# Opening phase rescheduled: the per-block normalise work is split into separate apply and store items, input loads move to the ScalarE queue, and the interleaving with projections and maxima is reordered

A Trainium2 kernel in raw Bass, reviewed for correctness before it was run.

## The reference

~~~python
import numpy as np
import jax
import jax.numpy as jnp
def _softmax(x, axis=-1):
    return jax.nn.softmax(x, axis=axis)
def _gelu(x):
    return jax.nn.gelu(x, approximate=True)
def _silu(x):
    return jax.nn.silu(x)
def _sigmoid(x):
    return jax.nn.sigmoid(x)
def _layernorm(x, axis=-1, eps=1e-05):
    m = jnp.mean(x, axis=axis, keepdims=True)
    v = jnp.var(x, axis=axis, keepdims=True)
    return (x - m) / jnp.sqrt(v + eps)
def _scatter_add(tgt, idx, src, axis=0):
    return tgt.at[idx].add(src)
def _segment_sum(src, seg, n):
    return jax.ops.segment_sum(src, seg, n)
kernel_name = 'mk_seq_preln_d1_jaxref_r4_1837bf'
def setup_inputs(seed: int=0):
    np.random.seed(seed)
    _w = jnp.asarray
    def _L0_attn_setup():
        import jax, jax.numpy as jnp
        import numpy as np
        MAX_WAVELENGTH = 10000.0
        NEG_INF = -1000000000.0
        def apply_rope(x):
            S, D = (x.shape[1], x.shape[-1])
            inv_freq = 1.0 / MAX_WAVELENGTH ** (jnp.arange(0, D, 2, dtype=jnp.float32) / D)
            t = jnp.arange(S, dtype=jnp.float32)[:, None] * inv_freq[None, :]
            emb = jnp.concatenate([t, t], axis=-1)
            cos = jnp.cos(emb)[None, :, None, :].astype(x.dtype)
            sin = jnp.sin(emb)[None, :, None, :].astype(x.dtype)
            x1, x2 = jnp.split(x, 2, axis=-1)
            rotated = jnp.concatenate([-x2, x1], axis=-1)
            return x * cos + rotated * sin
        key = jax.random.key(seed)
        k1, k2, k3 = jax.random.split(key, 3)
        B, S, dim = (2, 512, 256)
        x = jax.random.normal(k1, (B, S, dim), dtype=jnp.float32)
        w_qkv = jax.random.normal(k2, (dim, 3 * dim), dtype=jnp.float32) * dim ** (-0.5)
        w_proj = jax.random.normal(k3, (dim, dim), dtype=jnp.float32) * dim ** (-0.5)
        b_proj = jnp.zeros((dim,), dtype=jnp.float32)
        return {'x': x, 'w_qkv': w_qkv, 'w_proj': w_proj, 'b_proj': b_proj}
    _L0_attn_in = _L0_attn_setup()
    def _L0_ffn_setup():
        import jax, jax.numpy as jnp
        import numpy as np
        INPUT_SIZE = 256
        OUTPUT_SIZE = 256
        key = jax.random.key(seed)
        kx, kt, kp, ktn, kpn = jax.random.split(key, 5)
        x = jax.random.normal(kx, (8, 512, INPUT_SIZE), dtype=jnp.float32)
        theta = jax.random.normal(kt, (INPUT_SIZE, OUTPUT_SIZE), dtype=jnp.float32) * 0.02
        phi = jax.random.normal(kp, (INPUT_SIZE, OUTPUT_SIZE), dtype=jnp.float32) * 0.02
        theta_noise = jax.random.normal(ktn, (INPUT_SIZE, OUTPUT_SIZE), dtype=jnp.float32) * 0.01
        phi_noise = jax.random.normal(kpn, (INPUT_SIZE, OUTPUT_SIZE), dtype=jnp.float32) * 0.01
        return {'x': x, 'theta': theta, 'phi': phi, 'theta_noise': theta_noise, 'phi_noise': phi_noise}
    _L0_ffn_in = _L0_ffn_setup()
    _d = {'L0_attn_x': _L0_attn_in['x'], 'L0_attn_w_qkv': _L0_attn_in['w_qkv'], 'L0_attn_w_proj': _L0_attn_in['w_proj'], 'L0_attn_b_proj': _L0_attn_in['b_proj'], 'L0_ffn_theta': _L0_ffn_in['theta'], 'L0_ffn_phi': _L0_ffn_in['phi'], 'L0_ffn_theta_noise': _L0_ffn_in['theta_noise'], 'L0_ffn_phi_noise': _L0_ffn_in['phi_noise']}
    _x0 = _d['L0_attn_x']
    _d['L0_attn_x'] = jax.random.normal(jax.random.fold_in(jax.random.key(seed), 1), (4, 2048, 256), dtype=_x0.dtype)
    del _x0
    return _d
def reference(L0_attn_x, L0_attn_w_qkv, L0_attn_w_proj, L0_attn_b_proj, L0_ffn_theta, L0_ffn_phi, L0_ffn_theta_noise, L0_ffn_phi_noise):
    def _L0_attn_ref(x, w_qkv, w_proj, b_proj):
        import jax, jax.numpy as jnp
        import numpy as np
        MAX_WAVELENGTH = 10000.0
        NEG_INF = -1000000000.0
        def apply_rope(x):
            S, D = (x.shape[1], x.shape[-1])
            inv_freq = 1.0 / MAX_WAVELENGTH ** (jnp.arange(0, D, 2, dtype=jnp.float32) / D)
            t = jnp.arange(S, dtype=jnp.float32)[:, None] * inv_freq[None, :]
            emb = jnp.concatenate([t, t], axis=-1)
            cos = jnp.cos(emb)[None, :, None, :].astype(x.dtype)
            sin = jnp.sin(emb)[None, :, None, :].astype(x.dtype)
            x1, x2 = jnp.split(x, 2, axis=-1)
            rotated = jnp.concatenate([-x2, x1], axis=-1)
            return x * cos + rotated * sin
        B, S, dim = x.shape
        heads = 16
        head_dim = dim // heads
        scale = head_dim ** (-0.5)
        qkv = x @ w_qkv
        qkv = qkv.reshape(B, S, 3, heads, head_dim)
        Q, K, V = (qkv[:, :, 0], qkv[:, :, 1], qkv[:, :, 2])
        Q = apply_rope(Q)
        K = apply_rope(K)
        attn = jnp.einsum('bqhd,bkhd->bhqk', Q, K) * scale
        causal = jnp.tril(jnp.ones((S, S), dtype=bool))[None, None]
        attn = jnp.where(causal, attn, jnp.asarray(NEG_INF, attn.dtype))
        attn = jax.nn.softmax(attn, axis=-1)
        out = jnp.einsum('bhqk,bkhd->bqhd', attn, V).reshape(B, S, dim)
        return out @ w_proj + b_proj
    def _L0_ffn_ref(x, theta, phi, theta_noise, phi_noise):
        import jax, jax.numpy as jnp
        import numpy as np
        INPUT_SIZE = 256
        OUTPUT_SIZE = 256
        real = jnp.einsum('bti,io->bto', x, jnp.cos(theta + theta_noise))
        imag = jnp.einsum('bti,io->bto', x, jnp.sin(phi + phi_noise))
        return jnp.sqrt(real * real + imag * imag)
    x = L0_attn_x
    x = x + _L0_attn_ref(_layernorm(x, axis=-1), L0_attn_w_qkv, L0_attn_w_proj, L0_attn_b_proj)
    x = x + _L0_ffn_ref(_layernorm(x, axis=-1), L0_ffn_theta, L0_ffn_phi, L0_ffn_theta_noise, L0_ffn_phi_noise)
    return x
_drawn_inputs = setup_inputs
def setup_inputs(seed=0):
    import zlib
    import numpy as np
    out = dict(_drawn_inputs(seed))
    spreads = {'L0_attn_b_proj': (0.0, 0.1)}
    factors = {'L0_ffn_theta': 8.0, 'L0_ffn_theta_noise': 8.0}
    for name, (base, spread) in spreads.items():
        noise = np.random.default_rng([zlib.crc32(name.encode()), seed]).standard_normal(out[name].shape)
        drawn = base * np.exp(spread * noise) if base else spread * noise
        out[name] = jnp.asarray(drawn.astype(out[name].dtype))
    for name, factor in factors.items():
        out[name] = (out[name] * factor).astype(out[name].dtype)
    return out
~~~

## The kernel before

This version passed the check below.

Parts that the change does not touch are left out, as marked.

~~~python
from contextlib import ExitStack
import numpy as np
import concourse.bass as bass
from concourse import mybir
from concourse.alu_op_type import AluOpType as ALU
ACT = mybir.ActivationFunctionType
AX = mybir.AxisListType
F32 = mybir.dt.float32
BF16 = mybir.dt.bfloat16
P = 128
BATCH, SEQ, DIM, HEADS = 4, 2048, 256, 16
HD = DIM // HEADS
HG = 4
GROUPS = HEADS // HG
UNITS = BATCH * GROUPS
KT = DIM // P
SPAN = 512
SPANS = SEQ // SPAN
SUB = SPAN // P
TILES = SEQ // P
BLOCKS = BATCH * SPANS
GF = HG * HD
VW = 32
EPS = 1e-5
PARTS = 6
SPLIT_ROWS = PARTS * HD
Q_SLOTS = [(0, 3, 1), (3, 6, 2), (4, 5, 1)]
K_SLOTS = [(2, 5, 1), (1, 6, 4), (0, 1, 1)]
MAX_ROWS = P - SPLIT_ROWS
NEG = -1e30
ROPE_OPS = 12
REDUCE_OPS = 10
def share(item):
    return 1.0 if item[4] < item[2] // SUB else (item[2] % SUB + 1) / SUB
def vector_us(item):
    return 0.07 + 0.53 * share(item) if item[0] == "max" else 0.0
def project(d, c):
    return [("qkv", d, c, 0), ("qkv", d, c, 1)] + [("rope", d, c, n) for n in range(ROPE_OPS)]
def maxima(t):
    return [("max", 1, SUB * t + j, h, c) for j in range(SUB) for h in range(HG) for c in range(t + 1)]
AHEAD = [((1, 2), 0.01, 0.17), ((1, 3), 0.20, 0.25), ((2, 0), 0.48, 0.24), ((2, 1), 0.74, 0.24)]
def preparation():
    timed, now = [], 0.0
    def lay(items):
        nonlocal now
        for i in items:
            timed.append((now, i))
            now += 1.0 if i in head else vector_us(i)
    head = [("trans", 1, j) for j in range(SUB)]
    lay(head)
    for t in range(SPANS):
        chunks = maxima(t)
        trans = [("trans", 1, SUB * (t + 1) + j) for j in range(SUB)] if t + 1 < SPANS else []
        rows = [("maxrows", 1, t - 1, 0), ("maxrows", 1, t - 1, 1)] if t else []
        for n, i in enumerate(chunks):
            lay([i])
            if n in (4, 7) and rows:
                lay([rows.pop(0)])
            if trans and (n + 1 - len(chunks) // 4) * 5 > (SUB + 1 - len(trans)) * (len(chunks) * 3 // 4):
                lay([trans.pop(0)])
        lay(trans)
    for (d, c), start, length in AHEAD:
        items = project(d, c)
        for n, i in enumerate(items):
            at = start + (length * (n + 1) / len(items) if i[0] == "rope" else 0.02 * n)
            timed.append((now * at, i))
    timed += [(0.0, LATE[0]), (0.01 * now, LATE[1])]
    return sorted(((at / now * FULL, i) for at, i in timed), key=lambda p: p[0])
FULL = 1.005
LATE = [("maxrows", 0, SPANS - 1, 0), ("maxrows", 0, SPANS - 1, 1)]
ITEMS = preparation()
STEPS = [(t, j) for t in range(SPANS) for j in range(SUB * (t + 1))]
NSTEP = len(STEPS)
DIAG = SUB * SPANS
PLACES = 5
def widths(step):
    t, j = STEPS[step]
    return max(0, P * (j - SUB * t))
def spread():
    out, n = [], 0
    for s in range(NSTEP):
        for place in range(PLACES):
            reached = s + (1.0 if place == PLACES - 1 else 0.15 * (place + 1))
            here = []
            while n < len(ITEMS) and ITEMS[n][0] <= reached / NSTEP:
                here.append(ITEMS[n][1])
                n += 1
            out.append(here)
    out[-1] += [i for _, i in ITEMS[n:]]
    return out
PLAN = spread()
for _t in range(SPANS - 1):
    PLAN[PLACES * (STEPS.index((_t, SUB * (_t + 1) - 1)) + 1) + 4].append(("turn", 0, _t))
PLAN[-1].append(("turn", 0, SPANS - 1))
SEGMENT = [i for place in PLAN for i in place]
def opening():
    norm = [("stats", 0, 0)]
    for n in range(BLOCKS):
        norm += [("stats", 0, n + 1)] if n + 1 < BLOCKS else []
        norm += [("apply", 0, n)]
    norm += [("angles", 0)]
    def more(count):
        taken = norm[:count]
        del norm[:count]
        return taken
    items = more(8) + project(1, 0) + more(4) + project(1, 1) + more(8)
    items += [("trans", 1, j) for j in range(SUB)]
    rows = []
    for t, (d, c) in enumerate(((1, 2), (1, 3), (2, 0), (2, 1))):
        chunks = maxima(t)
        items += project(d, c)
        trans = [("trans", 1, SUB * (t + 1) + j) for j in range(SUB)] if t + 1 < SPANS else []
        for n, i in enumerate(chunks):
            items.append(i)
            if n in (4, 7) and rows:
                items.append(rows.pop(0))
            if n % 2:
                items += more(1)
            if trans and n >= len(chunks) - 2 * SUB and n % 2:
                items.append(trans.pop(0))
        rows = [("maxrows", 1, t, 0), ("maxrows", 1, t, 1)]
    return items + norm
FIRST_ITEMS = opening()
NO_BANK = ("rope", "stats", "apply", "angles")
DIAGONAL = [i for i in SEGMENT if i[0] == "max" and i[4] == i[2] // SUB]
X_BUFS = 3
RING = 3
def reader(item):
    if item[0] in ("max", "turn") or (item[0] == "trans" and item[2] < SUB and item[2] % 2):
        return "vector"
    return "scalar"
def readers(items):
    used = [reader(i) for i in items if i[0] not in NO_BANK]
    return {engine: used.count(engine) for engine in ("vector", "scalar")}
class Segment:
    def __init__(self, a, it, half):
        self.a, self.it, self.half = a, it, half
        self.first = isinstance(a, int) and a < 0
        if self.first:
            self.places = [FIRST_ITEMS]
            self.base = {"vector": 0, "scalar": 0}
        else:
            top = UNITS - 1 - a if isinstance(a, int) else 2
            self.places = [[i for i in place if i[1] <= top] for place in PLAN]
            start, each = readers(FIRST_ITEMS), readers(SEGMENT)
            self.base = {e: start[e] + each[e] * a for e in each}
            if isinstance(a, int) and a == UNITS - 1:
                missing = readers([i for i in SEGMENT if i[1] > 1])
                self.base = {e: self.base[e] - missing[e] for e in missing}
        self.bank, self.prior, self.number = {}, {}, {}
        last, count = {}, {"vector": 0, "scalar": 0}
        for i in (i for place in self.places for i in place):
            if i[0] in NO_BANK:
                continue
            bank = RING - 1 if i == ("turn", 0, SPANS - 1) else len(self.bank) % RING
            self.bank[i], self.prior[i] = bank, last.get(bank)
            last[bank] = i
# ... lines 158 to 168 left out
def layer_kernel(nc, x, w_qkv, w_proj, b_proj, theta, phi, theta_noise, phi_noise, cosines, sines,
                 identity, corner, normed, heads_out, out):
    x_v = x.rearrange("b (s j p) d -> (b s) p j d", p=P, j=SUB)
    out_v = out.rearrange("b (s j p) d -> (b s) p j d", p=P, j=SUB)
    heads_v = heads_out.rearrange("(n j p) d -> n p j d", p=P, j=SUB)
    with ExitStack() as ctx:
        def sb(name, shape, dt=F32):
            return ctx.enter_context(nc.sbuf_tensor(name, shape, dt))
        def sem(name):
            return ctx.enter_context(nc.semaphore(name))
# ... lines 179 to 186 left out
        banks = ctx.enter_context(nc.psum_tensor("banks", [P, 8, 512], F32))
# ... lines 188 to 203 left out
        with ExitStack() as stage:
            def sb2(name, shape, dt=F32):
                return stage.enter_context(nc.sbuf_tensor(name, shape, dt))
            def sem2(name):
                return stage.enter_context(nc.semaphore(name))
# ... lines 209 to 229 left out
            turns = sb2("turns", [P, KT * 2 * DIM])
            stats = sb2("stats", [P, SUB, 6])
            mv = sb2("mv", [P, 2, SUB, 2])
            rvar = sb2("rvar", [P, 2, SUB])
            rstd = sb2("rstd", [P, 2, SUB])
            xin = [stack[1][:, 0, n, :].bitcast(F32).rearrange("p (j d) -> p j d", j=SUB) for n in range(X_BUFS)]
            xn = probs[:, 0, :, :].rearrange("p (a s) n -> p a (s n)", a=2).rearrange("p a (j d) -> p a j d", j=SUB)
            xt = probs[:, 1, :, :].rearrange("p (a k) n -> p a k n", a=2)
            scores_bank = psum[0:4]
            scores_pair = [banks[:, 0:2, :], banks[:, 2:4, :]]
            ring = psum[4:4 + RING]
            out_bank = psum[7]
            s_xg = [sem2(f"span_input_loaded{n}") for n in range(2)]
            s_wg = [sem2(f"unit_weights_loaded{n}") for n in range(2)]
            s_ones = sem2("ones_set")
            s_vcopy = sem2("v_copied")
            s_scores = sem2("scores_ready")
            s_exp = sem2("exp_done")
            s_masked = sem2("diagonal_masked")
            s_av = sem2("values_summed")
            s_ocopy = sem2("output_copied")
            s_inv = sem2("denominators_inverted")
            s_ostore = [sem2(f"output_stored{n}") for n in range(2)]
            s_filled = {e: sem2(f"bank_filled_for_{e}") for e in ("vector", "scalar")}
            s_emptied = {e: sem2(f"bank_emptied_by_{e}") for e in ("vector", "scalar")}
            s_rope = sem2("rope_chain")
            s_msplit = sem2("maximum_split")
            N_EXP = 2 * NSTEP
            N_MSPLIT = 5 * SPANS
            N_ROPE = ROPE_OPS * SPANS
            def scratch_written(engine):
                for half in range(2):
                    engine.wait_ge(s_nout[half], 16 * (BLOCKS // 2))
            def segments(engine, run, opened=lambda: None):
                run(Segment(-1, -1, 1))
                opened()
                with engine.Fori(0, UNITS // 2 - 1) as it:
                    for half in range(2):
                        run(Segment(it * 2 + half, it, half))
                for half in range(2):
                    run(Segment(UNITS - 2 + half, UNITS // 2 - 1, half))
            def filled(engine, seg, item):
                engine.wait_ge(s_filled[reader(item)], seg.before(item) + 1)
            def emptied(engine, seg, item):
                engine.wait_ge(s_emptied[reader(item)], seg.before(item) + 1)
            def to_stack(qk, bank_bf, tile):
                return (qk[0:SPLIT_ROWS, :, :, tile * P:(tile + 1) * P].rearrange("p s h n -> p (s h) n"),
                        bank_bf[0:SPLIT_ROWS, :].rearrange("p (a n) -> p a n", n=P))
            def positive(value):
                return not isinstance(value, int) or value > 0
            def rope(pool, seg, i):
                _, d, c, n = i
                done = seg.unit(d) * N_ROPE + ROPE_OPS * c + n
                if positive(done):
                    pool.wait_ge(s_rope, done)
                if n < 4:
# ... lines 286 to 288 left out
                    if n == 0:
                        emptied(pool, seg, ("qkv", d, c, 1))
                        table = cos_t[:, c, :, :].unsqueeze(2).to_broadcast([P, 2 * SUB, HG, HD])
                        ins = nc.gpsimd.tensor_tensor(turned, source, table, ALU.mult)
                    elif n < 3:
                        own, other = [slice(e * HD // 2, (e + 1) * HD // 2) for e in (n - 1, 2 - n)]
                        table = sin_t[:, c, :, own].unsqueeze(2).to_broadcast([P, 2 * SUB, HG, HD // 2])
                        ins = nc.gpsimd.tensor_tensor(cross[:, :, :, own], source[:, :, :, other], table, ALU.mult)
                    else:
                        ins = nc.gpsimd.tensor_tensor(rotated[:, :], rotated[:, :], crossed[:, :], ALU.add)
                    ins.then_inc(s_rope, 1)
                    return
                k, s = (n - 4) // 2, n % 2
                last_use = ("trans", 1, SUB * ((c + 2) % SPANS) + SUB - 1)
                if n == 4 and (c >= 2 or d == 2):
                    filled(pool, seg, last_use)
                value = rotated[:, :].rearrange("p (s a d) -> p s a d", s=2, d=HD)[:, s, :, :]
                left = rest[:, s, :, :]
                by_slot = parts[:, c % 2, s, :, :].rearrange("p a (m d) -> p a m d", d=HD)
                first, last, step = (Q_SLOTS, K_SLOTS)[s][(0, 0, 1, 1)[k]]
                if k % 2 == 0:
                    src = (value, None, left)[k].unsqueeze(2)
                    count = len(range(first, last, step))
                    zero = zeros[:, :].unsqueeze(1).unsqueeze(1).to_broadcast([P, SUB * HG, count, HD])
                    ins = nc.gpsimd.tensor_tensor(by_slot[:, :, first:last:step, :],
                                                  src.to_broadcast([P, SUB * HG, count, HD]), zero, ALU.add)
                else:
                    dst = left if k == 1 else by_slot[:, :, (Q_SLOTS, K_SLOTS)[s][2][0], :]
                    ins = nc.gpsimd.tensor_tensor(dst, (value if k == 1 else left), by_slot[:, :, first, :], ALU.subtract)
                ins.then_inc(s_rope, 1)
            with nc.Block() as block:
                @block.sync
                def _(sp):
                    def load_weights(u, parity):
                        sp.dma_start(wg[:, parity, :, :], w_qkv[u % GROUPS]).then_inc(s_wg[parity], 16)
                    def load_span(u, c):
                        sp.dma_start(xg[:, c % 2, :, :],
                                     normed[u // GROUPS, :, :, c * SPAN:(c + 1) * SPAN]).then_inc(s_xg[c % 2], 16)
                    def constant(dst, src, semaphore):
                        sp.dma_start(dst, src).then_inc(semaphore, 16)
                    def load_block(n):
                        sp.dma_start(xin[n % X_BUFS], x_v[n]).then_inc(s_xin[n % X_BUFS], 16)
                    def store_normed(n):
                        sp.dma_start(normed[n // SPANS, :, :, bass.ds((n % SPANS) * SPAN, SPAN)],
                                     xt[:, n % 2, :, :]).then_inc(s_nout[n % 2], 16)
                    def load_late():
                        for src, dst, half in ((theta, trig_a, 0), (phi, trig_a, 1), (theta_noise, trig_b, 0),
                                               (phi_noise, trig_b, 1)):
                            constant(dst[:, :, half, :], src.rearrange("(k p) n -> p k n", p=P), s_trig_in)
                        constant(wproj[:, :, :], w_proj.rearrange("(k p) n -> p k n", p=P), s_late)
                        constant(bias[:, :], b_proj.rearrange("(a n) -> a n", a=1).to_broadcast([P, DIM]), s_late)
                    def run(seg):
                        for i in (i for place in seg.places for i in place):
                            if i[0] == "apply":
                                n = i[2]
                                if n + X_BUFS < BLOCKS:
                                    sp.wait_ge(s_xn, n + 1)
                                    load_block(n + X_BUFS)
                                sp.wait_ge(s_xte, n * 2 + 2)
                                store_normed(n)
                                if n in (1, 2):
                                    sp.wait_ge(s_nout[n - 1], 16)
                                    load_span(0, n - 1)
                                if n == SPANS - 1:
                                    load_late()
                            elif i[0] == "qkv" and i[3] == 1:
                                _, d, c, _ = i
                                if seg.first and d == 1 and c + 2 < SPANS:
                                    sp.wait_ge(s_nout[c], 32)
                                later = seg.unit(d) + (c + 2) // SPANS
                                if isinstance(later, int) and later >= UNITS:
                                    continue
                                filled(sp, seg, i)
                                if c == 2:
                                    load_weights(later, seg.parity(d + 1))
                                load_span(later, (c + 2) % SPANS)
                            elif i[0] == "turn":
                                t = i[2]
                                emptied(sp, seg, i)
                                u = seg.a
                                sp.dma_start(heads_v[(u // GROUPS) * SPANS + t, :, :, bass.ds((u % GROUPS) * GF, GF)],
                                             o_norm[:, t % 2, :, :]).then_inc(s_ostore[t % 2], 16)
                    constant(ident[:, :], identity, s_ident)
                    for n in range(X_BUFS):
                        load_block(n)
                    load_weights(0, 0)
                    constant(cos_t[:, :, :], cosines, s_const)
                    constant(sin_t[:, :, :], sines, s_const)
                    constant(diag_mask[:, :], corner, s_const)
                    segments(sp, run, lambda: scratch_written(sp))
                    for n in range(2):
                        sp.wait_ge(s_ostore[n], 16 + 16 * (UNITS * SPANS // 2))
                @block.tensor
                def _(pe):
                    def turn_block(n):
                        pe.wait_ge(s_xn, n + 1)
                        if n >= 2:
                            pe.wait_ge(s_xte, n * 2 - 2)
                        for k in range(KT):
                            for j in range(SUB):
                                mm = nc.tensor.transpose(psum[2 * (n % 2) + k][:, j * P:(j + 1) * P],
                                                         xn[:, n % 2, j, k * P:(k + 1) * P], ident[:, :])
                            mm.then_inc(s_xt, 1)
                    def item(seg, i):
                        if i[0] == "apply":
                            turn_block(i[2])
                        if i[0] in NO_BANK:
                            return
                        qk = stack[seg.parity(i[1])]
                        kind = i[0]
                        bank = ring[seg.bank[i]]
                        bank_bf = bank.bitcast(BF16)
                        if seg.prior[i] is not None:
                            emptied(pe, seg, seg.prior[i])
                        elif not seg.first:
                            pe.wait_ge(s_emptied["vector"], seg.base["vector"] - (seg.bank[i] < RING - 1))
                        if kind == "qkv":
                            _, d, c, pair = i
                            if pair == 0:
                                pe.wait_ge(s_xg[c % 2], (seg.unit(d) * 2 + c // 2 + 1) * 16)
                                if c == 0:
                                    pe.wait_ge(s_wg[seg.parity(d)], (seg.pair(d) + 1) * 16)
                            for j in range(2):
                                tile = 2 * pair + j
                                for k in range(KT):
                                    mm = nc.tensor.matmul(bank[:, j * 3 * GF:(j + 1) * 3 * GF],
                                                          xg[:, c % 2, k, tile * P:(tile + 1) * P], wg[:, seg.parity(d), k, :], start=(k == 0), stop=(k == KT - 1))
                            mm.then_inc(s_filled[reader(i)], 1)
                        elif kind == "trans":
                            c, j = i[2] // SUB, i[2] % SUB
                            if j == 0:
# ... lines 420 to 424 left out
                            mm.then_inc(s_filled[reader(i)], 1)
                        elif kind == "max":
                            _, _, tile, h, c = i
                            if h == 0 and c == 0 and tile % SUB == 0:
                                for n in ((2, 3) if tile == 0 else (3,)):
                                    emptied(pe, seg, ("trans", 1, tile + n))
                            wide = SPAN if c < tile // SUB else P * (tile % SUB + 1)
                            nc.tensor.matmul(bank[:, 0:wide], qk[0:SPLIT_ROWS, 0, h, tile * P:(tile + 1) * P],
                                             qk[0:SPLIT_ROWS, 1, h, c * SPAN:c * SPAN + wide],
                                             start=True, stop=True).then_inc(s_filled["vector"], 1)
                        elif kind == "maxrows":
                            _, d, t, half = i
                            if half == 0:
# ... lines 438 to 443 left out
                            mm.then_inc(s_filled[reader(i)], 1)
                        elif kind == "turn":
                            t = i[2]
                            pe.wait_ge(s_ocopy, seg.a * SPANS + t + 1)
# ... lines 448 to 450 left out
                    def scores(seg, s, h):
# ... lines 452 to 454 left out
                        if s > 0 and h % 2 == 0:
                            pe.wait_ge(s_exp, seg.a * N_EXP + 2 * (s - 1) + h // 2 + 1)
                        if t == SPANS - 1 and j == 0 and h == 0:
                            emptied(pe, seg, LATE[1])
                        mm = nc.tensor.matmul(scores_bank[h][:, w0:SPAN], qk[:, 1, h, j * P:(j + 1) * P],
# ... lines 460 to 462 left out
                    def values(seg, s):
# ... lines 464 to 466 left out
                        if j >= SUB * t:
                            pe.wait_ge(s_masked, seg.a * DIAG + SUB * t + (j - SUB * t) + 1)
                        if j == 0 and t > 0:
                            pe.wait_ge(s_ocopy, seg.a * SPANS + t)
                        for h in range(HG):
# ... lines 472 to 475 left out
                    def run(seg):
# ... lines 477 to 484 left out
                        for s in range(NSTEP):
                            for place in range(PLACES):
                                if place < HG and s + 1 < NSTEP:
                                    scores(seg, s + 1, place)
                                elif place == HG:
                                    values(seg, s)
                                for i in seg.places[PLACES * s + place]:
                                    item(seg, i)
                    def opened():
                        pe.wait_ge(s_ones, 4)
                        pe.wait_ge(s_xte, 2 * BLOCKS)
                        pe.wait_ge(s_late, 32)
                    pe.wait_ge(s_ident, 16)
                    pe.wait_ge(s_pool_setup, 3)
                    segments(pe, run, opened)
                @block.scalar
                def _(act):
                    def root(n):
                        act.wait_ge(s_rvar, n + 1)
                        nc.scalar.activation(rstd[:, n % 2, :], rvar[:, n % 2, :], ACT.Sqrt).then_inc(s_std, 1)
                    def copy_block(n):
                        for k in range(KT):
                            act.wait_ge(s_xt, n * 2 + k + 1)
                            if k == 0 and n >= 2:
                                act.wait_ge(s_nout[n % 2], n // 2 * 16)
                            nc.scalar.activation(xt[:, n % 2, k, :], psum[2 * (n % 2) + k][:, :], ACT.Copy).then_inc(s_xte, 1)
                    def item(seg, i):
                        if i[0] == "stats":
                            root(i[2])
                        elif i[0] == "apply":
                            copy_block(i[2])
                        if i[0] in NO_BANK or reader(i) != "scalar":
                            return
                        kind, d = i[0], i[1]
                        qk = stack[seg.parity(d)]
                        bank = ring[seg.bank[i]]
                        bank_bf = bank.bitcast(BF16)
                        filled(act, seg, i)
                        if kind == "qkv":
                            _, _, c, pair = i
                            used = seg.unit(d) * N_ROPE + ROPE_OPS * (c - 2) + 3
                            if pair == 0 and positive(used):
                                act.wait_ge(s_rope, used)
                                act.wait_ge(s_vcopy, seg.unit(d) * SPANS + c - 1)
                            nc.scalar.activation(raw[:, c % 2, :, 2 * pair:2 * pair + 2, :],
                                                 bank[:, 0:6 * GF].rearrange("p (j s n) -> p s j n", j=2, s=3),
                                                 ACT.Copy).then_inc(s_emptied["scalar"], 1)
                        elif kind == "trans":
                            tile = i[2]
                            c = tile // SUB
                            if tile % SUB == 0:
# ... lines 536 to 538 left out
                            nc.scalar.activation(*to_stack(qk, bank_bf, tile), ACT.Copy).then_inc(s_emptied["scalar"], 1)
                        else:
                            _, _, t, half = i
                            tile = SUB * t + 2 * half
# ... lines 543 to 545 left out
                    def exps(seg, s, pair):
                        w0 = widths(s)
                        act.wait_ge(s_scores, seg.a * N_EXP + 2 * s + pair + 1)
                        if s >= 2 and pair == 0:
                            act.wait_ge(s_av, seg.a * NSTEP + s - 1)
                        src = scores_pair[pair][:, :, w0:SPAN]
                        nc.scalar.activation(probs[:, s % 2, 2 * pair:2 * pair + 2, w0:SPAN], src, ACT.Exp).then_inc(s_exp, 1)
                    def run(seg):
# ... lines 554 to 559 left out
                        for s in range(NSTEP):
                            t, j = STEPS[s]
                            for place in range(PLACES):
                                if place in (1, 3) and s + 1 < NSTEP:
                                    exps(seg, s + 1, place // 2)
                                elif place == HG and j == SUB * (t + 1) - 1:
                                    act.wait_ge(s_av, seg.a * NSTEP + s + 1)
                                    act.wait_ge(s_filled["vector"], seg.before(("turn", 0, t - 1)) + 1 if t else seg.base["vector"])
                                    nc.scalar.activation(o_raw[:, :], out_bank[:, :], ACT.Copy).then_inc(s_ocopy, 1)
                                for i in seg.places[PLACES * s + place]:
                                    item(seg, i)
                    def opened():
                        act.wait_ge(s_setup, REDUCE_OPS)
                        for k in range(KT):
                            nc.scalar.activation(wave[:, k, :], trig_a[:, k, :, :].rearrange("p s n -> p (s n)"), ACT.Sin)
# ... lines 575 to 577 left out
                def _(dve):
# ... lines 579 to 606 left out
                    def block_stats(n):
                        half = n % 2
                        dve.wait_ge(s_xin[n % X_BUFS], 16 * (n // X_BUFS + 1))
                        for j in range(SUB):
                            nc.vector.bn_stats(stats[:, j, :], xin[n % X_BUFS][:, j, :]).then_inc(s_stat, 1)
                        dve.wait_ge(s_stat, n * 9 + 4)
                        if n >= 2:
                            dve.wait_ge(s_xn, n - 1)
                        for j in range(SUB):
                            nc.vector.bn_aggr(mv[:, half, j, :], stats[:, j, :]).then_inc(s_stat, 1)
                        dve.wait_ge(s_stat, n * 9 + 8)
                        nc.vector.tensor_scalar(rvar[:, half, :], mv[:, half, :, 1], EPS, None, ALU.add).then_inc(s_stat, 1)
                        dve.wait_ge(s_stat, n * 9 + 9)
                        nc.vector.reciprocal(rvar[:, half, :], rvar[:, half, :]).then_inc(s_rvar, 1)
                    def normalise_block(n):
# ... lines 622 to 625 left out
                        for j in range(SUB):
                            last = nc.vector.tensor_scalar(xn[:, half, j, :], xin[n % X_BUFS][:, j, :], mv[:, half, j, 0:1],
                                                           rstd[:, half, j:j + 1], ALU.subtract, ALU.mult)
                        last.then_inc(s_xn, 1)
                    def item(seg, i):
                        kind = i[0]
# ... lines 632 to 702 left out
                    def opened():
                        dve.wait_ge(s_xn, BLOCKS)
                    for n in range(2):
                        nc.vector.memset(inverse[:, n:n + 1], 0.0).then_inc(s_ostore[n], 16)
# ... lines 707 to 742 left out
        with ExitStack() as stage:
            def sb3(name, shape, dt=F32):
                return stage.enter_context(nc.sbuf_tensor(name, shape, dt))
            def sem3(name):
                return stage.enter_context(nc.semaphore(name))
# ... lines 748 to 785 left out
            with nc.Block() as block:
                @block.sync
                def _(sp):
                    def load(n, half):
                        sp.dma_start(heads3[:, half, :, :], heads_v[n]).then_inc(s_load[half], 16)
                        sp.dma_start(x3[:, half, :, :], x_v[n]).then_inc(s_load[half], 16)
                    def store(n, half):
                        sp.wait_ge(s_res, n + 2)
                        sp.dma_start(out_v[n], result[:, half, :, :]).then_inc(s_store[half], 16)
                    load(0, 0)
                    load(1, 1)
                    with sp.Fori(0, BLOCKS // 2 - 1) as it:
                        for half in range(2):
                            n = it * 2 + half
                            sp.wait_ge(s_ht, n * 2 + 2)
                            sp.wait_ge(s_mid, n * 2 + 2)
                            load(n + 2, half)
                            store(n, half)
                    store(BLOCKS - 2, 0)
                    store(BLOCKS - 1, 1)
                    for half in range(2):
                        sp.wait_ge(s_store[half], 16 + 16 * (BLOCKS // 2))
                @block.tensor
                def _(pe):
                    def front(n, half, count):
# ... lines 811 to 813 left out
                        for j in range(SUB):
# ... lines 815 to 817 left out
                            if j % 2:
                                mm.then_inc(s_ht, 1)
                    def project(n):
                        if not first(n):
                            pe.wait_ge(s_mid, n * 2)
# ... lines 823 to 864 left out
                @block.scalar
                def _(act):
                    def front(n):
                        for a in range(2):
                            act.wait_ge(s_ht, n * 2 + a + 1)
                            if a == 0 and not first(n):
                                act.wait_ge(s_proj, n * 2)
                            nc.scalar.activation(heads_t[:, 2 * a:2 * a + 2, :], heads_banks[:, 2 * a:2 * a + 2, :],
                                                 ACT.Copy).then_inc(s_htc, 1)
                    def root(n):
                        act.wait_ge(s_rv, n + 1)
                        nc.scalar.activation(rstd3[:, :], rvar3[:, :], ACT.Sqrt).then_inc(s_sd, 1)
                    def back(n):
                        for a in range(2):
                            act.wait_ge(s_nt, n * 2 + a + 1)
                            if a == 0:
                                act.wait_ge(s_wave, n * SUB + 1)
                            nc.scalar.activation(xn_t[:, 2 * a:2 * a + 2, :], xn_banks[:, 2 * a:2 * a + 2, :],
                                                 ACT.Copy).then_inc(s_ntc, 1)
                        for j in range(SUB):
                            if j == 0:
                                act.wait_ge(s_pow, n * 2 + 1)
                            act.wait_ge(s_wave, n * SUB + j + 2)
                            nc.scalar.activation(squares[:, j, :], wave_banks[j % 2], ACT.Square).then_inc(s_sq, 1)
                    def modulus(n, half, count):
                        act.wait_ge(s_pow, n * 2 + 3)
                        act.wait_ge(s_store[half], count * 16 + 16)
                        nc.scalar.activation(result[:, half, :, :], power[:, :, :], ACT.Sqrt).then_inc(s_mod, 1)
                    def step(n, half, count, has_next):
# ... lines 894 to 898 left out
                        modulus(n, half, count)
                    act.wait_ge(s_mod, 1)
                    front(0)
                    root(0)
# ... lines 903 to 980 left out
def kernel(L0_attn_x, L0_attn_w_qkv, L0_attn_w_proj, L0_attn_b_proj, L0_ffn_theta, L0_ffn_phi,
# ... lines 982 to 993 left out
    args = [nc.dram_tensor(name, a.shape, F32, kind="ExternalInput").ap() for name, a in arrays.items()]
    normed = nc.dram_tensor("normed", [BATCH, P, KT, SEQ], F32, kind="Internal").ap()
    heads_out = nc.dram_tensor("heads_out", [BATCH * SEQ, DIM], F32, kind="Internal").ap()
    out = nc.dram_tensor("out", [BATCH, SEQ, DIM], F32, kind="ExternalOutput").ap()
# ... lines 998 to 1000 left out
~~~

## The change

The opening normalises sixteen input blocks while it prepares the first attention unit. The change splits the old "apply" step, so that VectorE normalises block n while TensorE transposes, ScalarE copies and SP stores block n-1. Input blocks are now prefetched from the ScalarE DMA queue, so a load no longer queues behind a store on SP. The projections and maxima are interleaved more tightly with this pipeline to shorten the opening.

~~~diff
--- before.py
+++ after.py
@@ -92,37 +92,41 @@
 for _t in range(SPANS - 1):
     PLAN[PLACES * (STEPS.index((_t, SUB * (_t + 1) - 1)) + 1) + 4].append(("turn", 0, _t))
 PLAN[-1].append(("turn", 0, SPANS - 1))
 SEGMENT = [i for place in PLAN for i in place]
+OPENING_BLOCKS = 12
 def opening():
     norm = [("stats", 0, 0)]
     for n in range(BLOCKS):
         norm += [("stats", 0, n + 1)] if n + 1 < BLOCKS else []
         norm += [("apply", 0, n)]
-    norm += [("angles", 0)]
+        norm += [("store", 0, n - 1)] if n else []
+    norm += [("store", 0, BLOCKS - 1), ("angles", 0)]
     def more(count):
         taken = norm[:count]
         del norm[:count]
         return taken
-    items = more(8) + project(1, 0) + more(4) + project(1, 1) + more(8)
+    items = more(9) + project(1, 0) + more(3) + project(1, 1) + more(OPENING_BLOCKS)
     items += [("trans", 1, j) for j in range(SUB)]
     rows = []
     for t, (d, c) in enumerate(((1, 2), (1, 3), (2, 0), (2, 1))):
         chunks = maxima(t)
-        items += project(d, c)
+        ahead = project(d, c)
+        items.append(ahead.pop(0))
         trans = [("trans", 1, SUB * (t + 1) + j) for j in range(SUB)] if t + 1 < SPANS else []
         for n, i in enumerate(chunks):
             items.append(i)
+            if n == 6:
+                items += ahead
             if n in (4, 7) and rows:
                 items.append(rows.pop(0))
-            if n % 2:
-                items += more(1)
+            items += more(1)
             if trans and n >= len(chunks) - 2 * SUB and n % 2:
                 items.append(trans.pop(0))
         rows = [("maxrows", 1, t, 0), ("maxrows", 1, t, 1)]
     return items + norm
 FIRST_ITEMS = opening()
-NO_BANK = ("rope", "stats", "apply", "angles")
+NO_BANK = ("rope", "stats", "apply", "store", "angles")
 DIAGONAL = [i for i in SEGMENT if i[0] == "max" and i[4] == i[2] // SUB]
 X_BUFS = 3
 RING = 3
 def reader(item):
@@ -256,8 +260,10 @@
             s_msplit = sem2("maximum_split")
             N_EXP = 2 * NSTEP
             N_MSPLIT = 5 * SPANS
             N_ROPE = ROPE_OPS * SPANS
+            def load_block(engine, n):
+                engine.dma_start(xin[n % X_BUFS], x_v[n]).then_inc(s_xin[n % X_BUFS], 16)
             def scratch_written(engine):
                 for half in range(2):
                     engine.wait_ge(s_nout[half], 16 * (BLOCKS // 2))
             def segments(engine, run, opened=lambda: None):
@@ -325,10 +331,8 @@
                         sp.dma_start(xg[:, c % 2, :, :],
                                      normed[u // GROUPS, :, :, c * SPAN:(c + 1) * SPAN]).then_inc(s_xg[c % 2], 16)
                     def constant(dst, src, semaphore):
                         sp.dma_start(dst, src).then_inc(semaphore, 16)
-                    def load_block(n):
-                        sp.dma_start(xin[n % X_BUFS], x_v[n]).then_inc(s_xin[n % X_BUFS], 16)
                     def store_normed(n):
                         sp.dma_start(normed[n // SPANS, :, :, bass.ds((n % SPANS) * SPAN, SPAN)],
                                      xt[:, n % 2, :, :]).then_inc(s_nout[n % 2], 16)
                     def load_late():
@@ -338,13 +342,10 @@
                         constant(wproj[:, :, :], w_proj.rearrange("(k p) n -> p k n", p=P), s_late)
                         constant(bias[:, :], b_proj.rearrange("(a n) -> a n", a=1).to_broadcast([P, DIM]), s_late)
                     def run(seg):
                         for i in (i for place in seg.places for i in place):
-                            if i[0] == "apply":
+                            if i[0] == "store":
                                 n = i[2]
-                                if n + X_BUFS < BLOCKS:
-                                    sp.wait_ge(s_xn, n + 1)
-                                    load_block(n + X_BUFS)
                                 sp.wait_ge(s_xte, n * 2 + 2)
                                 store_normed(n)
                                 if n in (1, 2):
                                     sp.wait_ge(s_nout[n - 1], 16)
@@ -369,9 +370,9 @@
                                 sp.dma_start(heads_v[(u // GROUPS) * SPANS + t, :, :, bass.ds((u % GROUPS) * GF, GF)],
                                              o_norm[:, t % 2, :, :]).then_inc(s_ostore[t % 2], 16)
                     constant(ident[:, :], identity, s_ident)
                     for n in range(X_BUFS):
-                        load_block(n)
+                        load_block(sp, n)
                     load_weights(0, 0)
                     constant(cos_t[:, :, :], cosines, s_const)
                     constant(sin_t[:, :, :], sines, s_const)
                     constant(diag_mask[:, :], corner, s_const)
@@ -389,9 +390,9 @@
                                 mm = nc.tensor.transpose(psum[2 * (n % 2) + k][:, j * P:(j + 1) * P],
                                                          xn[:, n % 2, j, k * P:(k + 1) * P], ident[:, :])
                             mm.then_inc(s_xt, 1)
                     def item(seg, i):
-                        if i[0] == "apply":
+                        if i[0] == "store":
                             turn_block(i[2])
                         if i[0] in NO_BANK:
                             return
                         qk = stack[seg.parity(i[1])]
@@ -510,9 +511,12 @@
                             nc.scalar.activation(xt[:, n % 2, k, :], psum[2 * (n % 2) + k][:, :], ACT.Copy).then_inc(s_xte, 1)
                     def item(seg, i):
                         if i[0] == "stats":
                             root(i[2])
-                        elif i[0] == "apply":
+                        elif i[0] == "apply" and i[2] + X_BUFS < BLOCKS:
+                            act.wait_ge(s_xn, i[2] + 1)
+                            load_block(act, i[2] + X_BUFS)
+                        elif i[0] == "store":
                             copy_block(i[2])
                         if i[0] in NO_BANK or reader(i) != "scalar":
                             return
                         kind, d = i[0], i[1]
~~~

## The check

The check is the build for the chip, then a run in the instruction-level simulator with its race detector on. The run must end, and the outputs must be finite and agree with the reference within bounds. The ways it can end:

A. it passes
B. a data race: two accesses to the same memory (SBUF, PSUM or DRAM) that nothing orders, a PSUM bank conflict among them
C. a semaphore race: a wait that different increments can meet, or an increment or clear that is not ordered with a wait and can change what the wait sees
D. deadlock or hang: instructions wait on each other for ever, whether the build finds the cycle, the simulator stops, or the run times out
E. NaN or inf turns up in an output or on the way
F. wrong values: finite, but they differ from the reference by more than the check allows
G. a read of memory that was never written or still holds another tile's data, or an access out of bounds
H. the build refuses the kernel: no space, an operand or instruction that the hardware rules do not allow, or a check of the builder such as low-precision accumulation
I. the chip stops the program with an error

## The review, before the run

Every engine walks the same `FIRST_ITEMS` in order. A wait is therefore safe only if the item that feeds it stands earlier in that list, at least for the engine that must issue it.

**Input buffers `xin`.** SP loads blocks 0 to 2. ScalarE loads block n+3 after `act.wait_ge(s_xn, i[2] + 1)`, the condition SP used before. `s_xin[n % 3]` is now raised from two queues. VectorE has already waited for the earlier load before it raises `s_xn`, so the increments are ordered. Block 3 is issued at apply 0, ahead of stats 3. Safe.

**`rvar`, `rstd`, `mv`.** `block_stats(n)` still waits for `s_xn` at n-1, so slot reuse follows normalise n-2. Stats n+1 still precedes apply n. Safe.

**`xn`, two halves.** Apply n overwrites the half that `turn_block(n-2)` reads. Store n-2 stands before apply n in the list. The guard should be in the omitted head of `normalise_block`, which the diff does not touch. No cycle here.

**PSUM 0 to 3 and `xt`.** `turn_block` waits for `s_xte` at 2n-2. `copy_block` waits for `s_nout[n % 2]` at `n // 2 * 16`. Both waits are unchanged and both refer to earlier stores. The ring banks 4 to 6 follow list order through `prior`, and "store" was added to `NO_BANK`, so the ring counts skip it. Safe.

**Stores against projection loads on SP.** This place deserves the least trust. The new `norm` list is:

- indices 0 to 2: stats0, stats1, apply0
- indices 3 to 5: stats2, apply1, store0
- indices 6 to 8: stats3, apply2, store1
- indices 9 to 11: stats4, apply3, store2
- indices 12 to 14: stats5, apply4, store3

`more(9)` takes everything through store1, and then `project(1, 0)` follows. At store1 SP issues `load_span(0, 0)`, so the first projection has its input.

At `("qkv", 1, 0, 1)` SP still runs this unchanged code:

`if seg.first and d == 1 and c + 2 < SPANS: sp.wait_ge(s_nout[c], 32)`

With c = 0 it waits for `s_nout[0]` at 32. That protects the following `load_span(0, 2)`, which reads block 2 of `normed`. The only visible increment of `s_nout[0]` is `store_normed` for even n, 16 each.

SP has issued store 0 and store 1 by then, so `s_nout[0]` stops at 16. Store 2 is at index 11, inside the `more(3)` that comes after `project(1, 0)`. SP itself must issue it, and SP is stopped at the wait in front of it.

A preset of the semaphore does not rescue this. `scratch_written` expects exactly `16 * (BLOCKS // 2)` = 128, which is eight stores of 16. `copy_block(2)` takes 16 to mean that store 0 has landed.

The old list had apply2, which carried store 2, at index 6 of `more(8)`, so the wait could be met. The same fault repeats for c = 1. `s_nout[1]` at 32 needs store 3 at index 14, but `project(1, 1)` comes after index 11.

The other engines then stop as well. `load_span(0, 1)` sits in store 2 on SP, so TensorE never gets `s_xg[1]` for the projection of span 1. ScalarE stops no later than `copy_block(4)`, which needs `s_nout[0]` at 32. Nothing outside SP can break this.

**Shapes, dtypes, numerics.** The arithmetic and access patterns are unchanged. The ScalarE DMA is a plain fp32 copy, which the Trainium skill's DMA page allows on that queue. Nothing before the stall looks racy or illegal.

A list that placed store 2 before the first projection and store 3 before the second would meet both waits.

Chances: A 2%, B 2%, C 2%, D 91%, E 0.5%, F 0.5%, G 1%, H 0.5%, I 0.5%.

Forecast: D.

## The result

The version deadlocked.

~~~text
DeadlockException: Deadlock detected!
simulate(): machine quiescent with 52 timeline(s) still parked — deadlock:
  core 0 I-11316: parked on SemWait { wait: SyncWait { sync_type: semaphore, id: 135, ant_name: Some("bank_emptied_by_scalar"), wait_mode: sem_ge_imm, wait_value: Some(4), wait_reg: None }, receive_overhead_ns: 35 }
  core 0 I-11318: parked on DeviceAcquire { device: Engine { engine: Pool, component: WAIT_STAGE }, role: OTHER, parts: DeviceParts { mask: 65535, mode: 0 } }
  core 0 I-11320: parked on DeviceAcquire { device: Engine { engine: Pool, component: WAIT_STAGE }, role: OTHER, parts: DeviceParts { mask: 65535, mode: 0 } }
  core 0 I-11322: parked on DeviceAcquire { device: Engine { engine: Pool, component: WAIT_STAGE }, role: OTHER, parts: DeviceParts { mask: 65535, mode: 0 } }
  core 0 I-11324: parked on DeviceAcquire { device: Engine { engine: Pool, component: WAIT_STAGE }, role: OTHER, parts: DeviceParts { mask: 65535, mode: 0 } }
  core 0 I-11326: parked on DeviceAcquire { device: Engine { engine: Pool, component: WAIT_STAGE }, role: OTHER, parts: DeviceParts { mask: 65535, mode: 0 } }
  core 0 I-11328: parked on DeviceAcquire { device: Engine { engine: Pool, component: WAIT_STAGE }, role: OTHER, parts: DeviceParts { mask: 65535, mode: 0 } }
  core 0 I-11330: parked on DeviceAcquire { device: Engine { engine: Pool, component: WAIT_STAGE }, role: OTHER, parts: DeviceParts { mask: 65535, mode: 0 } }
  core 0 I-11332: parked on DeviceAcquire { device: Engine { engine: Pool, component: WAIT_STAGE }, role: OTHER, parts: DeviceParts { mask: 65535, mode: 0 } }
  core 0 I-393: parked on DeviceAcquire { device: Engine { engine: PE, component: WAIT_STAGE }, role: OTHER, parts: DeviceParts { mask: 65535, mode: 0 } }
  core 0 I-393: parked on SemWait { wait: SyncWait { sync_type: semaphore, id: 119, ant_name: Some("span_input_loaded1"), wait_mode: sem_ge_imm, wait_value: Some(16), wait_reg: None }, receive_overhead_ns: 29 }
  core 0 I-394: parked on DeviceAcquire { device: Engine { engine: PE, component: WAIT_STAGE }, role: OTHER, parts: DeviceParts { mask: 65535, mode: 0 } }
  core 0 I-395: parked on DeviceAcquire { device: Engine { engine: PE, component: WAIT_STAGE }, role: OTHER, parts: DeviceParts { mask: 65535, mode: 0 } }
  core 0 I-396: parked on DeviceAcquire { device: Engine { engine: PE, component: WAIT_
~~~

## The repair

A later version passed the same check. Against the failing version:

~~~diff
--- before.py
+++ after.py
@@ -341,27 +341,30 @@
                             constant(dst[:, :, half, :], src.rearrange("(k p) n -> p k n", p=P), s_trig_in)
                         constant(wproj[:, :, :], w_proj.rearrange("(k p) n -> p k n", p=P), s_late)
                         constant(bias[:, :], b_proj.rearrange("(a n) -> a n", a=1).to_broadcast([P, DIM]), s_late)
                     def run(seg):
                         for i in (i for place in seg.places for i in place):
                             if i[0] == "store":
                                 n = i[2]
                                 sp.wait_ge(s_xte, n * 2 + 2)
                                 store_normed(n)
-                                if n in (1, 2):
-                                    sp.wait_ge(s_nout[n - 1], 16)
-                                    load_span(0, n - 1)
+                                c = {1: 0, 2: 1, 4: 2, 5: 3}.get(n)
+                                if c is not None:
+                                    sp.wait_ge(s_nout[c % 2], 16 * (c // 2 + 1))
+                                    if c >= 2:
+                                        filled(sp, seg, ("qkv", 1, c - 2, 1))
+                                    load_span(0, c)
                                 if n == SPANS - 1:
                                     load_late()
                             elif i[0] == "qkv" and i[3] == 1:
                                 _, d, c, _ = i
                                 if seg.first and d == 1 and c + 2 < SPANS:
-                                    sp.wait_ge(s_nout[c], 32)
+                                    continue
                                 later = seg.unit(d) + (c + 2) // SPANS
                                 if isinstance(later, int) and later >= UNITS:
                                     continue
                                 filled(sp, seg, i)
                                 if c == 2:
                                     load_weights(later, seg.parity(d + 1))
                                 load_span(later, (c + 2) % SPANS)
                             elif i[0] == "turn":
                                 t = i[2]
~~~

## Which parts matter

Each of these was run through the same check:

- only the part of the repair at lines 350 to 352 (from `if n in (1, 2):`) of the failing version: deadlocked, as before
- only the part of the repair at lines 358 to 358 (from `sp.wait_ge(s_nout[c], 32)`) of the failing version: deadlocked, as before

## Why

**The fault.** SP waits for a semaphore value that only a later instruction on SP can bring about. The wait is the unchanged line `sp.wait_ge(s_nout[c], 32)` in the `qkv` branch. What changed is the list it is walked in: `items = more(9) + project(1, 0) + more(3) + project(1, 1) + more(OPENING_BLOCKS)`, with the store of block n now one round behind its apply.

**Order on SP.** `more(9)` ends with `store1`, so SP has issued `store_normed(0)` and `store_normed(1)` and then `load_span(0, 0)`. The next SP item that acts is `("qkv", 1, 0, 1)`. With c = 0 it waits for `s_nout[0]` at 32.

Only even blocks raise that semaphore, 16 each, so it stands at 16 after store 0. The second 16 comes from store 2. That is index 11 of `norm`, in the `more(3)` after `project(1, 0)`, behind the wait in SP's own stream.

In the old list `("apply", 0, 2)` carried store 2 and stood at index 6 of `more(8)`, ahead of the wait.

**From there to the message.** `load_span(0, 1)` sits in SP's store 2 item, so `s_xg[1]` stays at 0.
- TensorE gets through both projections of span 0 and the transposes of block 2. It then parks at `("qkv", 1, 1, 0)`, which needs (0·2 + 0 + 1)·16 = 16. This is the printed wait on `span_input_loaded1`.
- The first four ring items are the projections of spans 0 and 1, all read by ScalarE. `("qkv", 1, 1, 1)` is the fourth.
- GpSimd, at the first rope step of span 1, waits for it to be emptied. This is the printed wait on `bank_emptied_by_scalar` at 4.

The same wait for c = 1 could not have been met either. It needs store 3 at index 14, after `project(1, 1)`. The run never got that far.

**The repair.** It has two parts, and the runs show that neither is enough alone.
- With only the part at lines 350 to 352, the old wait still stands before store 2, so SP stops at the same place.
- With only `continue` at line 358, the wait is gone, but so are the loads of spans 2 and 3 that followed it. By the code, TensorE then waits at `("qkv", 1, 2, 0)` for `s_xg[0]` at 32. SP stops at store 7, which stands in the list between `("qkv", 1, 2, 0)` and `("qkv", 1, 2, 1)` and needs transposes that TensorE would issue after the stalled projection. SP's next load on that semaphore, at `("qkv", 1, 2, 1)`, comes after that wait. No message of that run is printed.

Together they move `load_span(0, 2)` and `load_span(0, 3)` to stores 4 and 5. Both stand after `project(1, 1)`, behind the stores they need: 0 and 2 for `s_nout[0]` at 32, 1 and 3 for `s_nout[1]` at 32. For c = 0 and 1 the new table repeats the old waits.

The repair is a cure, not a silencing. The wait for the stored span is kept, and `filled(sp, seg, ("qkv", 1, c - 2, 1))` keeps the `xg` buffer from being overwritten while TensorE still reads it. These guards order the loads and are not what frees SP. Dropping them was not run.

The repair has no unrelated lines. It leaves the list, the ScalarE loads and the apply/store split as they were, so those are not faults in themselves.

**Not settled.** The printed tool text breaks off before any line for SP, so SP's own wait is read from the code. Reordering the list instead, with store 2 before the first projection and store 3 before the second, would also meet both waits by count. It was not run.

## On a chip

Yes, the chip would hang as well: SP's in-order stream would wait for an increment from a DMA that it has not yet issued, and no other engine supplies it. This rests on the code and on the Trainium skill's page on debugging hangs, which names unsatisfiable semaphore waits as a usual cause of a kernel-level hang.

## The review in hindsight

The review was right, in both letter and cause. The deciding step was to write out `norm` with indices and walk it as SP alone: "Store 2 is at index 11, inside the `more(3)` that comes after `project(1, 0)`." It then asked who raises `s_nout[0]` and found 16 against a wait of 32. It ruled out a preset through `scratch_written` and `copy_block(2)`. It also predicted TensorE's wait on `s_xg[1]`, which the tool printed.

One statement is looser than the code allows: "ScalarE stops no later than `copy_block(4)`". In list order `("qkv", 1, 1, 0)` comes before store 4, and ScalarE's copy of that bank first waits in `filled(act, seg, i)` for a matmul that TensorE never issues. ScalarE therefore stops there. The bound is true, and the forecast did not depend on it.

## What to carry to other kernels

When a schedule list drives several engines, re-check every semaphore wait in each engine's stream after any reordering, including waits on lines the diff does not touch. Count the increments that stand before the wait, and look first for waits whose increment the same engine must issue later. When a wait that also guards a load is taken out, move the load with its guards: here, putting `continue` in place of the wait, which dropped the loads as well, still deadlocked.
